# Order of the layer-norm statistics and the aggregation add within the Vector engine's node step

A Trainium2 kernel in raw Bass, reviewed for correctness before it was run.

## The reference

~~~python
import numpy as np
import jax
import jax.numpy as jnp
def _softmax(x, axis=-1):
    return jax.nn.softmax(x, axis=axis)
def _gelu(x):
    return jax.nn.gelu(x, approximate=True)
def _silu(x):
    return jax.nn.silu(x)
def _sigmoid(x):
    return jax.nn.sigmoid(x)
def _layernorm(x, axis=-1, eps=1e-05):
    m = jnp.mean(x, axis=axis, keepdims=True)
    v = jnp.var(x, axis=axis, keepdims=True)
    return (x - m) / jnp.sqrt(v + eps)
def _scatter_add(tgt, idx, src, axis=0):
    return tgt.at[idx].add(src)
def _segment_sum(src, seg, n):
    return jax.ops.segment_sum(src, seg, n)
kernel_name = 'mk_gnn_resnorm_d2_gnn_r64_dd279e'
def setup_inputs(seed: int=0):
    np.random.seed(seed)
    _w = jnp.asarray
    def _rec_inputs():
        import jax
        import jax.numpy as jnp
        _gk = jax.random.key(seed)
        x = -0.0002117 + 1 * jax.random.normal(jax.random.fold_in(_gk, 1), (10000, 512), jnp.float32)
        src = jax.random.randint(jax.random.fold_in(_gk, 2), (5000,), 0, 10000, jnp.int32)
        dst = jnp.minimum((10000 * jax.random.uniform(jax.random.fold_in(_gk, 3), (5000,)) ** 2.0).astype(jnp.int32), 9999)
        _o = jnp.argsort(dst, stable=True)
        src = src[_o]
        dst = dst[_o]
        edge_type_2 = jax.random.randint(jax.random.fold_in(_gk, 12), (5000,), 0, 2, jnp.int32)
        return (x, src, dst, edge_type_2)
    x, src, dst, edge_type_2 = _rec_inputs()
    def _L0_gnn_setup():
        import jax, jax.numpy as jnp
        import numpy as np
        N_NODES = 50000
        N_EDGES = 150000
        D_IN = 512
        D_OUT = 512
        LN_EPS = 1e-05
        key = jax.random.key(seed)
        k_x, k_e, k_ws, k_wn = jax.random.split(key, 4)
        x = jax.random.normal(k_x, (N_NODES, D_IN), dtype=jnp.float32)
        edge_index = jax.random.randint(k_e, (2, N_EDGES), 0, N_NODES, dtype=jnp.int64)
        scale = 1.0 / np.sqrt(D_IN)
        w_self = jax.random.normal(k_ws, (D_OUT, D_IN), dtype=jnp.float32) * scale
        w_neigh = jax.random.normal(k_wn, (D_OUT, D_IN), dtype=jnp.float32) * scale
        bias = jnp.zeros((D_OUT,), dtype=jnp.float32)
        gamma = jnp.ones((D_OUT,), dtype=jnp.float32)
        beta = jnp.zeros((D_OUT,), dtype=jnp.float32)
        return {'x': x, 'edge_index': edge_index, 'w_self': w_self, 'w_neigh': w_neigh, 'bias': bias, 'gamma': gamma, 'beta': beta}
    _L0_gnn_all = _L0_gnn_setup()
    _L0_gnn_in = {k: v for k, v in _L0_gnn_all.items() if k in ('w_self', 'w_neigh', 'bias', 'gamma', 'beta')}
    del _L0_gnn_all
    def _L1_gnn_setup():
        import jax, jax.numpy as jnp
        import numpy as np
        NUM_RELATIONS = 2
        NUM_BASES = 30
        HIDDEN = 512
        N_NODES = 10000
        N_EDGES = 2500
        def rgcn_gate_layer(x, row, col, edge_type, basis, att, gate_w, root, bias):
            H = x.shape[1]
            w = jnp.einsum('rb,bio->rio', att, basis)
            x_j = x[col]
            msgs = []
            for r in range(NUM_RELATIONS):
                gate = jax.nn.sigmoid(x_j @ gate_w[r, :, 0])
                msgs.append(gate[:, None] * x_j @ w[r])
            msg = jnp.where((edge_type == 0)[:, None], msgs[0], msgs[1])
            agg = jax.ops.segment_sum(msg, row, num_segments=x.shape[0])
            return agg + x @ root + bias
        key = jax.random.key(seed)
        ks = jax.random.split(key, 16)
        H, R, B = (HIDDEN, NUM_RELATIONS, NUM_BASES)
        bound = 1.0 / np.sqrt(B * H)
        u = lambda k, shape: jax.random.uniform(k, shape, jnp.float32, -bound, bound)
        inp = {'x': jax.random.normal(ks[0], (N_NODES, H), jnp.float32), 'edge_index': jax.random.randint(ks[1], (2, N_EDGES), 0, N_NODES, jnp.int32), 'edge_type': jax.random.randint(ks[2], (N_EDGES,), 0, R, jnp.int32), 'basis1': u(ks[3], (B, H, H)), 'att1': u(ks[4], (R, B)), 'gate_w1': u(ks[5], (R, H, 1)), 'root1': u(ks[6], (H, H)), 'bias1': u(ks[7], (H,)), 'basis2': u(ks[8], (B, H, H)), 'att2': u(ks[9], (R, B)), 'gate_w2': u(ks[10], (R, H, 1)), 'root2': u(ks[11], (H, H)), 'bias2': u(ks[12], (H,))}
        return inp
    _L1_gnn_all = _L1_gnn_setup()
    _L1_gnn_in = {k: v for k, v in _L1_gnn_all.items() if k in ('basis1', 'att1', 'gate_w1', 'root1', 'bias1', 'basis2', 'att2', 'gate_w2', 'root2', 'bias2')}
    del _L1_gnn_all
    return {'x': x, 'src': src, 'dst': dst, 'edge_type_2': edge_type_2, 'L0_gnn_w_self': _L0_gnn_in['w_self'], 'L0_gnn_w_neigh': _L0_gnn_in['w_neigh'], 'L0_gnn_bias': _L0_gnn_in['bias'], 'L0_gnn_gamma': _L0_gnn_in['gamma'], 'L0_gnn_beta': _L0_gnn_in['beta'], 'L1_gnn_basis1': _L1_gnn_in['basis1'], 'L1_gnn_att1': _L1_gnn_in['att1'], 'L1_gnn_gate_w1': _L1_gnn_in['gate_w1'], 'L1_gnn_root1': _L1_gnn_in['root1'], 'L1_gnn_bias1': _L1_gnn_in['bias1'], 'L1_gnn_basis2': _L1_gnn_in['basis2'], 'L1_gnn_att2': _L1_gnn_in['att2'], 'L1_gnn_gate_w2': _L1_gnn_in['gate_w2'], 'L1_gnn_root2': _L1_gnn_in['root2'], 'L1_gnn_bias2': _L1_gnn_in['bias2']}
def reference(x, src, dst, edge_type_2, L0_gnn_w_self, L0_gnn_w_neigh, L0_gnn_bias, L0_gnn_gamma, L0_gnn_beta, L1_gnn_basis1, L1_gnn_att1, L1_gnn_gate_w1, L1_gnn_root1, L1_gnn_bias1, L1_gnn_basis2, L1_gnn_att2, L1_gnn_gate_w2, L1_gnn_root2, L1_gnn_bias2):
    import jax
    import jax.numpy as jnp
    def _L0_gnn_ref(x, edge_index, w_self, w_neigh, bias, gamma, beta):
        import jax, jax.numpy as jnp
        import numpy as np
        N_NODES = 50000
        N_EDGES = 150000
        D_IN = 512
        D_OUT = 512
        LN_EPS = 1e-05
        n = x.shape[0]
        s, d = (edge_index[0], edge_index[1])
        agg = jax.ops.segment_sum(x[s], d, num_segments=n)
        cnt = jax.ops.segment_sum(jnp.ones(s.shape[0], x.dtype), d, num_segments=n)
        agg = agg / jnp.maximum(cnt, 1.0)[:, None]
        h = x @ w_self.T + agg @ w_neigh.T + bias
        mu = jnp.mean(h, axis=-1, keepdims=True)
        var = jnp.mean(jnp.square(h - mu), axis=-1, keepdims=True)
        hn = (h - mu) * jax.lax.rsqrt(var + LN_EPS) * gamma + beta
        return jax.nn.relu(hn)
    def _L1_gnn_ref(x, edge_index, edge_type, basis1, att1, gate_w1, root1, bias1, basis2, att2, gate_w2, root2, bias2):
        import jax, jax.numpy as jnp
        import numpy as np
        NUM_RELATIONS = 2
        NUM_BASES = 30
        HIDDEN = 512
        N_NODES = 10000
        N_EDGES = 2500
        def rgcn_gate_layer(x, row, col, edge_type, basis, att, gate_w, root, bias):
            H = x.shape[1]
            w = jnp.einsum('rb,bio->rio', att, basis)
            x_j = x[col]
            msgs = []
            for r in range(NUM_RELATIONS):
                gate = jax.nn.sigmoid(x_j @ gate_w[r, :, 0])
                msgs.append(gate[:, None] * x_j @ w[r])
            msg = jnp.where((edge_type == 0)[:, None], msgs[0], msgs[1])
            agg = jax.ops.segment_sum(msg, row, num_segments=x.shape[0])
            return agg + x @ root + bias
        row, col = (edge_index[0], edge_index[1])
        h = jax.nn.relu(rgcn_gate_layer(x, row, col, edge_type, basis1, att1, gate_w1, root1, bias1))
        out = rgcn_gate_layer(h, row, col, edge_type, basis2, att2, gate_w2, root2, bias2)
        return out
    edge_index = jnp.stack([src, dst])
    x = _layernorm(x + _L0_gnn_ref(x, edge_index, L0_gnn_w_self, L0_gnn_w_neigh, L0_gnn_bias, L0_gnn_gamma, L0_gnn_beta), axis=-1)
    x = _layernorm(x + _L1_gnn_ref(x, edge_index, edge_type_2, L1_gnn_basis1, L1_gnn_att1, L1_gnn_gate_w1, L1_gnn_root1, L1_gnn_bias1, L1_gnn_basis2, L1_gnn_att2, L1_gnn_gate_w2, L1_gnn_root2, L1_gnn_bias2), axis=-1)
    return x
_drawn_inputs = setup_inputs
def setup_inputs(seed=0):
    import zlib
    import numpy as np
    out = dict(_drawn_inputs(seed))
    spreads = {'L0_gnn_bias': (0.0, 0.1), 'L0_gnn_gamma': (1.0, 0.2), 'L0_gnn_beta': (0.0, 0.1)}
    factors = {'L1_gnn_basis1': 8.0,
     'L1_gnn_att1': 8.0,
     'L1_gnn_gate_w1': 40.414,
     'L1_gnn_root1': 8.0,
     'L1_gnn_bias1': 24.339,
     'L1_gnn_basis2': 8.0,
     'L1_gnn_att2': 8.0,
     'L1_gnn_gate_w2': 64.0,
     'L1_gnn_root2': 7.26,
     'L1_gnn_bias2': 8.0}
    for name, (base, spread) in spreads.items():
        noise = np.random.default_rng([zlib.crc32(name.encode()), seed]).standard_normal(out[name].shape)
        drawn = base * np.exp(spread * noise) if base else spread * noise
        out[name] = jnp.asarray(drawn.astype(out[name].dtype))
    for name, factor in factors.items():
        out[name] = (out[name] * factor).astype(out[name].dtype)
    return out
~~~

## The kernel before

This version passed the check below.

Parts that the change does not touch are left out, as marked.

~~~python
from contextlib import ExitStack
import numpy as np
import concourse.bass as bass
from concourse import mybir
F32 = mybir.dt.float32
F32R = mybir.dt.float32r
BF16 = mybir.dt.bfloat16
I32 = mybir.dt.int32
ALU = mybir.AluOpType
ACT = mybir.ActivationFunctionType
P = 128
D = 512
KC = D // P
PAIR = 2 * P
LN_EPS = 1e-5
RELATIONS = 2
NODES = 10000
NODE_TILES = -(-NODES // P)
NODE_STEPS = -(-NODES // PAIR)
LAST_ROWS = NODES - (NODE_TILES - 1) * P
EDGES = 5000
ET = 40
EP = EDGES // ET
EDGE_STEPS_0 = -(-EDGES // PAIR)
EDGE_STEPS = EDGE_STEPS_0 + 1
POS_TILES = 2 * EDGE_STEPS
POSITIONS = POS_TILES * P
NO_EDGE = float(1 << 20)
BASES = 30
QUARTERS = 4
BP = BASES * QUARTERS
CHUNK_Q = 4
CHUNKS = P // CHUNK_Q
SORT_ITER = 8
SORT_TILES = ET // SORT_ITER
CLASSES = (NODE_TILES, RELATIONS * NODE_TILES)
PROLOGUE_CHUNKS = (20, 2)
EDGE_CHUNKS = CHUNKS - PROLOGUE_CHUNKS[0]
NODE_CHUNKS = CHUNKS - PROLOGUE_CHUNKS[1]
# ... lines 40 to 52 left out
SORTS = range(2)
CHUNKS_BEFORE = 4
LOOK_SLOTS = 3
def prologue(nc, m):
    with ExitStack() as ctx:
        inner = ctx.enter_context(ExitStack())
        def sb(name, shape, dt):
            return ctx.enter_context(nc.sbuf_tensor(name, shape, dt))
# ... lines 61 to 63 left out
        def sem(name):
            mine.append(ctx.enter_context(nc.semaphore(name)))
# ... lines 66 to 138 left out
        def for_pool(name):
            return [m.ctx.enter_context(nc.semaphore(f"{name}{s}")) for s in SORTS]
# ... lines 141 to 174 left out
        def _(sp):
# ... lines 176 to 197 left out
            for c in range(2):
                sp.wait_ge(mixed, first + c - 1)
                load_chunk(sp, m, 1, c, c, chunk_in)
                made_rows_out(first - 2 + c, c)
            for c in range(2):
                sp.wait_ge(bank_copied, first + c + 3)
                store_made(sp, m, 1, c, c, made_stored)
            for c in range(2):
# ... lines 206 to 258 left out
        def _(pe):
            pe.sem_inc(bank_copied, 2)
            def basis_chunk(n, c, basis=0):
                pe.wait_ge(chunk_in[c], 8 * (n - c) + 16)
                pe.wait_ge(bank_copied, n + 1)
                basis_group(nc, m, basis, c, 6 + c).then_inc(mixed, 1)
            def histogram_tile(s, t, first=False):
                return nc.tensor.matmul(ps_count[s],
                                        one_low[s][:, bass.ds(t, 1), :].rearrange("p a b -> p (a b)"),
# ... lines 268 to 310 left out
            for s in SORTS:
                if s == 0:
                    basis_chunk(PROLOGUE_CHUNKS[0], 0, 1)
                pe.wait_ge(put_ready[s], 1)
                def put_tile(t, first=False):
                    slot = one_slot[s][:, bass.ds(t, 1), :].rearrange("p a b -> p (a b)")
                    return nc.tensor.matmul(ps_put[s], slot,
# ... lines 318 to 354 left out
        def _(dve):
# ... lines 356 to 362 left out
            for s in SORTS:
# ... lines 364 to 375 left out
                v.scalar_tensor_tensor(out=key[s][:], in0=klass[s][:], scalar=float(P), in1=low[s][:],
                                       op0=ALU.mult, op1=ALU.add).then_inc(keys_ready[s], 1)
            dve.wait_ge(const_ready, 1)
            chain(v.tensor_scalar(part_int[:], part_int[:], QUARTERS - 1, None, ALU.bitwise_and))
# ... lines 380 to 437 left out
            for s in SORTS:
                chain(v.tensor_tensor(pos[s][:], base[s][:], rank[s][:], ALU.add))
                chain(v.tensor_copy(pos_i[s][:], pos[s][:]))
                v.tensor_scalar(tile_i[s][:], pos_i[s][:], 7, None, ALU.logical_shift_right)
                v.tensor_scalar(vals[s][:, 0, :], key[s][:], 1.0, None, ALU.add)
                v.tensor_copy(vals[s][:, 1, :], pay[s][:])
                chain(v.tensor_scalar(slot_i[s][:], pos_i[s][:], P - 1, None, ALU.bitwise_and))
                v.tensor_copy(vals_hi[s][:], vals[s][:])
                v.tensor_copy(tile_f[s][:], tile_i[s][:])
                chain(v.tensor_copy(slot_f[s][:], slot_i[s][:]))
                v.tensor_tensor(vals_lo[s][:], vals[s][:], vals_hi[s][:], ALU.subtract)
                v.tensor_tensor(one_slot[s], deep(iota_b[0:EP, 0:P], ET), wide(slot_f[s][:], P), ALU.is_equal)
                chain(v.tensor_tensor(one_tile[s], deep(iota_b[0:EP, 0:POS_TILES], ET),
                                      wide(tile_f[s][:], POS_TILES), ALU.is_equal))
                for h, part in enumerate((vals_hi[s], vals_lo[s])):
                    for k in range(2):
                        done = v.tensor_tensor(put[s][:, :, h, k, :], one_tile[s], wide(part[:, k, :], POS_TILES),
                                               ALU.mult)
                done.then_inc(put_ready[s], 1)
            def masks(s):
                dve.wait_ge(put_done[s], 1)
                v.tensor_copy(keys_out[s][:, 1:], ps_put[s][:, 2 * POS_TILES:3 * POS_TILES])
                chain(v.tensor_copy(payloads[s][:], ps_put[s][:, 3 * POS_TILES:]))
                v.tensor_tensor(m.row_of[s][:], ps_put[s][:, POS_TILES:2 * POS_TILES], payloads[s][:], ALU.add)
                v.tensor_tensor(keys_out[s][:, 1:], ps_put[s][:, 0:POS_TILES], keys_out[s][:, 1:], ALU.add
                                ).then_inc(keys_out_ready[s], 1)
                dve.wait_ge(keys_turned[s], 1)
# ... lines 465 to 468 left out
            for s in SORTS:
                n = CLASSES[s]
                v.tensor_scalar(empty[:, 0:n], hist[s][:, 0:n], 0.0, NO_EDGE, ALU.is_equal, ALU.mult)
                chain(v.tensor_tensor(last[:, 0:n], start[s][:, 0:n], hist[s][:, 0:n], ALU.add))
                chain(v.scalar_tensor_tensor(out=last[:, 0:n], in0=last[:, 0:n], scalar=-1.0, in1=empty[:, 0:n],
                                             op0=ALU.add, op1=ALU.add))
                chain(v.tensor_copy(m.last_edge[s][:, 0:n], last[:, 0:n]))
            chain(v.tensor_scalar(m.per_edge[:], hist[0][:, 0:NODE_TILES], 1.0, None, ALU.max))
            v.reciprocal(m.per_edge[:], m.per_edge[:])
            dve.wait_ge(bias_in, 16 * (2 * len(m.biases) + 2))
            v.tensor_copy(m.row_pick[:], m.row_pick_f[:])
            chain(v.tensor_copy(m.bias_rows[:], bias_f))
            v.tensor_tensor(m.bias_rows[32:33], bias_f[32:33], m.bias_rows[32:33].bitcast(F32), ALU.subtract
                            ).then_inc(bias_split, 1)
            masks(1)
        inner.close()
        clear(nc, mine)
def shared(nc, ctx, m):
    def sb(name, shape, dt):
        return ctx.enter_context(nc.sbuf_tensor(name, shape, dt))
    m.psum = ctx.enter_context(nc.psum_tensor("psum", [P, 8, 512], F32))
# ... lines 490 to 505 left out
    m.e_rows_in, m.edges_in = [[[ctx.enter_context(nc.semaphore(f"{name}{kind}_{i}")) for i in range(ring)]
                                for kind, ring in enumerate(rings)]
                               for name, rings in (("e_rows_in", (4, 4, 4)), ("edges_in", (2, 3, 3)))]
    m.key_d = [nc.dram_tensor(f"key_d{s}", [EDGES], F32).ap() for s in range(2)]
    m.low_d = [nc.dram_tensor(f"low_d{s}", [EDGES], BF16).ap() for s in range(2)]
    m.same_d = [nc.dram_tensor(f"same_d{s}", [POSITIONS], BF16).ap() for s in range(2)]
class At:
    def __init__(self, ring, j, o, early=False):
        self.ring, self.j, self.o, self.early = ring, j, o, early
    def back(self, k):
        return At(self.ring, self.j, self.o - k, self.early)
    def count(self, per=1, more=0):
        return per * self.ring * self.j + (per * (self.o + 1) + more)
    def index(self, per=1, more=0):
        return per * self.ring * self.j + (per * self.o + more)
    def slot(self, n):
# ... lines 522 to 524 left out
    def within(self, steps):
        return not isinstance(self.j, int) or 0 <= self.ring * self.j + self.o < steps
    def is_step(self, n):
        return isinstance(self.j, int) and self.ring * self.j + self.o == n
def sweep(eng, ring, full, steps, skew, step, early=0, after_early=None):
    loops = full // ring
    for o in range(ring):
        step(At(ring, 0, o, ring * early > o))
    for lo, hi in ((1, min(early, loops)), (max(early, 1), loops)):
        if lo < hi:
            with eng.Fori(lo, hi) as j:
                for o in range(ring):
                    step(At(ring, j, o, lo < early))
        if lo < early and after_early:
            after_early()
    for o in range(loops * ring, steps + skew):
# ... lines 541 to 544 left out
def product(nc, m, out, slot, c, w_hi, w_lo, bias):
    if bias is not None:
        nc.tensor.matmul(out, m.row_pick[:], m.bias_rows[:, bias, :], start=True, stop=False)
    for k in range(KC):
        hi = m.x_hi[:, slot, k, c * P:(c + 1) * P]
        lo = m.x_lo[:, slot, k, c * P:(c + 1) * P]
        nc.tensor.matmul(out, hi, w_hi(k), start=(bias is None and k == 0), stop=False)
        nc.tensor.matmul(out, hi, w_lo(k), start=False, stop=False)
        done = nc.tensor.matmul(out, lo, w_hi(k), start=False, stop=(k == KC - 1))
# ... lines 554 to 574 left out
def layer(nc, m, kind, source, out, table, edge_weights=None):
# ... lines 576 to 580 left out
    steps, full = NODE_STEPS, NODES // PAIR
    norm = kind != 1
    x_ring, g_ring = (6, 2) if kind == 0 else (3, 3)
    store_lag = (6, 4, 5)[kind]
    positions = PAIR * e_steps
    e_early, n_early = (EDGE_CHUNKS // e_ring, NODE_CHUNKS // n_ring) if kind == 0 else (0, 0)
    with ExitStack() as ctx:
        inner = ctx.enter_context(ExitStack())
        mine = []
        def sem(what):
            mine.append(ctx.enter_context(nc.semaphore(f"layer{kind}_{what}")))
# ... lines 592 to 618 left out
        added = sem("added")
        squared = sem("squared")
        stat_step = sem("stat_step")
        var_ready = sem("var_ready")
        std_ready = sem("std_ready")
        norm_ready = sem("norm_ready")
        normed = sem("normed")
        gained = sem("gained")
        shifted = sem("shifted")
        resid_squared = sem("resid_squared")
        ready = sem("ready")
        result, result_ring = (m.y, 2) if kind == 0 else (m.t, 3)
# ... lines 631 to 645 left out
        NEXT_STEPS = range(1, 5)
# ... lines 647 to 649 left out
        def rows_of(ap, now):
            if tiles(now) == 1:
                return ap[full * PAIR:NODES, :].unsqueeze(1), LAST_ROWS, 1
            block_rows = ap[0:full * PAIR, :].rearrange("(q c p) o -> q p c o", c=2, p=P)
            return block_rows[bass.ds(now.index(), 1)].rearrange("a p c o -> (a p) c o"), P, 2
        def gathered(now):
            per = 16 * 2 * relations
# ... lines 657 to 665 left out
        def _(sp):
# ... lines 667 to 672 left out
            def edge_step(at):
                if at.within(EDGE_CHUNKS):
                    sp.wait_ge(basis_done, at.count())
                    load_chunk(sp, m, 0, at.slot(2), at.index(1, PROLOGUE_CHUNKS[0]), basis_in)
                now = at.back(1)
                if now.within(EDGE_CHUNKS):
                    sp.wait_ge(basis_copied, now.count())
                    store_made(sp, m, 0, now.slot(2), now.index(1, PROLOGUE_CHUNKS[0]), basis_stored)
            if kind == 0:
                sweep(sp, e_ring, EDGE_CHUNKS, EDGE_CHUNKS, 1, edge_step)
            sp.wait_ge(e_turned, e_steps + e_ring)
            def step(at):
                now = at
                if now.within(steps):
# ... lines 687 to 689 left out
                    if now.early:
                        sp.wait_ge(basis_done, now.count(1, EDGE_CHUNKS))
                        load_chunk(sp, m, 1, now.slot(2), now.index(1, PROLOGUE_CHUNKS[1]), basis_in)
                now = at.back(2)
                if kind == 2 and now.within(steps):
                    rows, p, c = rows_of(m.x1, now)
                    if now.is_step(0):
                        sp.wait_ge(e_lo_ready, e_steps + 1)
                    sp.wait_ge(added, now.count())
                    sp.dma_start(m.y[0:p, now.slot(2), 0:c], rows).then_inc(extra_in[now.slot(2)], 16)
                if at.early and not at.is_step(0):
                    made_rows_out(at.back(1))
                now = at.back(store_lag)
                if now.within(steps):
                    rows, p, c = rows_of(out, now)
                    sp.wait_ge(ready, now.count())
                    sp.dma_start(rows, result[0:p, now.slot(result_ring), 0:c]
                                 ).then_inc(stored[now.slot(result_ring)], 16)
                if next_edge and at.is_step(0):
                    sp.wait_ge(edge_lo, 1)
                    if kind == 0:
# ... lines 711 to 713 left out
            def made_rows_out(now):
                sp.wait_ge(basis_copied, now.count(1, EDGE_CHUNKS))
                store_made(sp, m, 1, now.slot(2), now.index(1, PROLOGUE_CHUNKS[1]), basis_stored)
            sweep(sp, n_ring, full, steps, store_lag, step, n_early, lambda: made_rows_out(At(n_ring, n_early, -1)))
            for slot in range(result_ring):
# ... lines 719 to 723 left out
        def _(pool):
            def edge_step(now):
# ... lines 726 to 728 left out
                pool.wait_ge(e_turned, now.count())
                nc.gpsimd.tensor_copy(m.index[:, 2 * slot:2 * slot + 2],
                                      m.row_of[s][:, bass.ds(now.index(2), 2)]).then_inc(e_index_ready, 1)
                pool.wait_ge(e_index_ready, now.count())
                pool.sem_inc(e_index_seen, 1)
                for c in range(2):
                    index = m.index[:, 2 * slot + c:2 * slot + c + 1]
                    pool.indirect_dma_start(out=m.x[:, slot, c, :], out_offset=None, in_=source,
                                            in_offset=bass.IndirectOffsetOnAxis(ap=index, axis=0),
                                            bounds_check=NODES - 1, oob_is_err=False).then_inc(e_rows_in[slot], 16)
            sweep(pool, e_ring, e_steps, e_steps, 0, edge_step)
            all_edges_stored(pool)
            def gathers(now):
# ... lines 742 to 744 left out
                for r in range(relations):
                    done = nc.gpsimd.tensor_copy(
                        m.index[:, 4 * slot + 2 * r:4 * slot + 2 * r + n],
                        m.last_edge[s][:, bass.ds(now.index(2, r * NODE_TILES), n)])
                if kind == 0:
                    done = nc.gpsimd.memset(m.g[:, 0, slot], 0.0)
# ... lines 751 to 753 left out
                for r in range(relations):
                    for c in range(n):
                        at_index = 4 * slot + 2 * r + c
                        pool.indirect_dma_start(
                            out=edge_sums(slot)[:, r, c, :], out_offset=None, in_=table[0:positions],
                            in_offset=bass.IndirectOffsetOnAxis(ap=m.index[:, at_index:at_index + 1], axis=0),
                            bounds_check=positions - 1, oob_is_err=False).then_inc(edges_in[slot], 16)
            def step(at):
                if at.within(steps):
                    gathers(at)
                now = at.back(3)
                if kind == 0 and now.within(steps):
                    slot, n = now.slot(3), tiles(now)
                    pool.wait_ge(normed, now.count())
                    nc.gpsimd.tensor_tensor(m.t[:, slot, 0:n], m.t[:, slot, 0:n], deep(m.gamma_b[:], n), ALU.mult
                                            ).then_inc(gained, 1)
            sweep(pool, n_ring, full, steps, 3, step)
        @block.tensor
        def _(pe):
# ... lines 773 to 779 left out
            def edge_step(at):
                now = at.back(1)
                if now.within(e_steps):
                    if gated:
# ... lines 784 to 790 left out
                relation = 0
                now = at.back(3)
                if now.within(e_steps):
                    pe.wait_ge(e_lo_ready, now.count(1, 1))
                    pe.wait_ge(e_copied, now.count())
                    if gated:
                        relation = (now.index() >= pairs_0) * KC
                def chunk_of(w, k):
                    if not gated:
                        return w[:, k, :]
                    return w[:, bass.ds(relation + k, 1), :].rearrange("p a o -> p (a o)")
                for c in range(2):
                    if now.within(e_steps):
                        done = product(nc, m, m.product(now.slot(2))[:, c, :], now.slot(2), c,
                                       lambda k: chunk_of(we_hi, k), lambda k: chunk_of(we_lo, k), None)
                    if at.early and c == 0:
                        pe.wait_ge(basis_in[at.slot(2)], at.uses(2, 16))
                        pe.wait_ge(e_summed, at.count())
# ... lines 809 to 815 left out
            def step(at):
                now = at
                if now.within(steps):
                    pe.wait_ge(rows_in[now.slot(x_ring)], now.uses(x_ring, 16))
                    pe.wait_ge(lo_ready, now.count())
                    if kind == 0:
                        pe.wait_ge(basis_copied,
                                   now.index(1, EDGE_CHUNKS) if now.early else EDGE_CHUNKS + NODE_CHUNKS)
                    done = transposes(nc, m, m.x[:, now.slot(x_ring)], now.slot(2), tiles(now))
                    done.then_inc(turned, 1)
                now = at.back(1)
                if now.within(steps):
                    if now.is_step(0):
# ... lines 829 to 832 left out
                for c in range(2):
                    if now.within(steps) and c < tiles(now):
                        done = product(nc, m, m.product(now.slot(2))[:, c, :], now.slot(2), c,
                                       lambda k: m.w_node_hi[:, k, :], lambda k: m.w_node_lo[:, k, :], kind)
                    if at.early and c == 0:
                        pe.wait_ge(basis_in[at.slot(2)], at.uses(2, 16, 16 * (EDGE_CHUNKS // 2)))
                        pe.wait_ge(lo_ready, at.count(1, 1))
# ... lines 840 to 844 left out
        def _(dve):
# ... lines 846 to 848 left out
            if kind == 0:
                v.memset(m.sum4[:], 0.0)
                v.memset(m.sq4[:], 0.0)
            v.memset(m.sums[:, 1, :, PAIR - 1:PAIR], 0.0).then_inc(zeroed, 1)
            if edge_weights:
                dve.wait_ge(edge_hi, 1)
                v.tensor_tensor(we_lo[:, 0:KC], we_in[:, 0:KC], we_hi[:, 0:KC].bitcast(F32), ALU.subtract
                                ).then_inc(edge_lo, 1)
            else:
# ... lines 858 to 869 left out
            def edge_step(at):
                now = at.back(2)
                if now.within(e_steps):
                    slot = now.slot(2)
                    dve.wait_ge(e_turned, now.count(1, e_ring))
                    dve.wait_ge(e_lo_ready, now.count())
                    for k in range(KC):
                        done = v.tensor_tensor_scan(m.sums[:, slot, k, :],
                                                    m.same[s][:, bass.ds(now.index(PAIR), PAIR)],
                                                    m.turned(slot)[:, k, :], m.sums[:, 1 - slot, k, PAIR - 1:PAIR],
                                                    ALU.mult, ALU.add)
                    done.then_inc(e_summed, 1)
                if gated and at.within(e_steps):
                    slot = at.slot(e_ring)
                    relation = (at.index() >= pairs_0) * D
                    dve.wait_ge(e_rows_in[slot], at.uses(e_ring, 32))
                    for c in range(2):
                        done = v.scalar_tensor_tensor(out=m.g[:, 0, slot % 2, c, :], in0=m.x[:, slot, c, :],
                                                      scalar=1.0, in1=m.gate_b[:, bass.ds(relation, D)],
                                                      op0=ALU.mult, op1=ALU.mult,
                                                      accum_out=m.logits[:, slot, c:c + 1])
                    done.then_inc(e_logits_ready, 1)
                if now.within(e_steps):
                    slot = now.slot(2)
                    dve.wait_ge(e_hi_ready, now.count())
                    v.tensor_tensor(m.x_lo[:, slot], m.sums[:, slot], m.x_hi[:, slot].bitcast(F32),
                                    ALU.subtract).then_inc(e_lo_ready, 1)
                if at.early:
                    copy_made(at, 0)
                if at.is_step(3):
                    dve.wait_ge(node_hi, 1)
                    v.tensor_tensor(m.w_node_lo[:], m.w_node_stage[:], m.w_node_hi[:].bitcast(F32), ALU.subtract
                                    ).then_inc(node_lo, 1)
            if kind == 0:
                for slot in range(2):
                    dve.sem_inc(basis_stored[slot], 64)
            sweep(dve, e_ring, e_steps, e_steps, 2, edge_step, e_early)
            dve.sem_inc(lo_ready, 2)
            dve.sem_inc(added, 2)
            for slot in range(result_ring):
                dve.sem_inc(stored[slot], 16)
            dve.sem_inc(norm_ready, 1)
            if kind == 0:
                dve.sem_inc(rows_free, n_ring)
            dve.wait_ge(e_lo_ready, e_steps + 1)
            def step(at):
                first, second = at.back(3), at.back(5)
                stats = norm and (first.within(steps) or (kind == 0 and second.within(steps)))
                if stats:
                    if first.within(steps):
                        dve.wait_ge(squared, first.count())
                    if kind == 0 and second.within(steps):
                        dve.wait_ge(resid_squared, second.count())
                    past = at.back(1).slot(2)
                    turn = first.index()
                    dve.wait_ge(norm_ready, turn + 1)
                    v.tensor_scalar(m.neg_mean[:], m.sum4[:, past], -1.0 / D, None, ALU.mult)
                    v.tensor_scalar(m.mean_sq[:], m.sq4[:, past], 1.0 / D, LN_EPS, ALU.mult, ALU.add
                                    ).then_inc(stat_step, 1)
                    dve.wait_ge(stat_step, 3 * turn + 1)
                    v.tensor_tensor(m.var[:], m.neg_mean[:], m.neg_mean[:], ALU.mult).then_inc(stat_step, 1)
                    dve.wait_ge(stat_step, 3 * turn + 2)
                    v.tensor_tensor(m.var[:], m.mean_sq[:], m.var[:], ALU.subtract).then_inc(var_ready, 1)
                now = at.back(2)
                if now.within(steps):
                    slot, n, t = now.slot(2), tiles(now), now.slot(3)
                    if now.is_step(0):
                        all_edges_stored(dve)
                    dve.wait_ge(multiplied, now.count(1, 2))
                    dve.wait_ge(edges_in[now.slot(g_ring)], gathered(now))
                    edge_rows = edge_sums(now.slot(g_ring))
                    product_of, sums = m.product(slot), m.t[:, t]
                    if kind == 0:
                        for c in range(n):
                            done = v.scalar_tensor_tensor(
                                out=sums[:, c, :], in0=edge_rows[:, 0, c, :],
                                scalar=m.per_edge[:, bass.ds(now.index(2, c), 1)], in1=product_of[:, c, :],
                                op0=ALU.mult, op1=ALU.add, accum_out=m.sum4[:, at.slot(2), c:c + 1])
                        done.then_inc(added, 1)
                    else:
                        dve.wait_ge(stored[t], now.uses(3, 16))
                        v.tensor_tensor(sums[:, 0:n], product_of[:, 0:n], edge_rows[:, 0, 0:n], ALU.add
                                        ).then_inc(part_added, 1)
                        dve.wait_ge(part_added, now.count(kind, 1 - kind))
                        if kind == 1:
                            v.tensor_tensor(sums[:, 0:n], sums[:, 0:n], edge_rows[:, 1, 0:n], ALU.add
                                            ).then_inc(added, 1)
                        else:
                            v.tensor_tensor(sums[:, 0:n], sums[:, 0:n], edge_rows[:, 1, 0:n], ALU.add
                                            ).then_inc(part_added, 1)
                            dve.wait_ge(part_added, now.count(2))
                            dve.wait_ge(extra_in[slot], now.uses(2, 16))
                            for c in range(n):
                                done = v.scalar_tensor_tensor(
                                    out=sums[:, c, :], in0=sums[:, c, :], scalar=1.0, in1=m.y[:, slot, c, :],
                                    op0=ALU.mult, op1=ALU.add, accum_out=m.sum4[:, at.slot(2), c:c + 1])
                            done.then_inc(added, 1)
                if stats:
                    dve.wait_ge(std_ready, first.count())
                    v.reciprocal(m.rstd[:, at.slot(2)], m.std[:]).then_inc(stat_step, 1)
                    dve.wait_ge(stat_step, 3 * turn + 3)
                    v.tensor_tensor(m.shift[:, at.slot(2)], m.neg_mean[:], m.rstd[:, at.slot(2)], ALU.mult
                                    ).then_inc(norm_ready, 1)
                now = at.back(4)
                if kind == 0 and now.within(steps):
                    slot, n = now.slot(3), tiles(now)
                    dve.wait_ge(gained, now.count())
                    v.tensor_tensor(m.t[:, slot, 0:n], m.t[:, slot, 0:n], deep(m.beta_b[:], n), ALU.add
                                    ).then_inc(shifted, 1)
                    dve.wait_ge(shifted, now.count())
                    dve.wait_ge(stored[now.slot(2)], now.uses(2, 16))
                    for c in range(n):
                        done = v.scalar_tensor_tensor(
                            out=m.y[:, now.slot(2), c, :], in0=m.t[:, slot, c, :], scalar=0.0,
                            in1=m.x[:, now.slot(n_ring), c, :], op0=ALU.max, op1=ALU.add,
                            accum_out=m.sum4[:, at.slot(2), 2 + c:3 + c])
                    done.then_inc(rows_free, 1)
                if at.early:
                    copy_made(at, EDGE_CHUNKS)
                now = at
                if now.within(steps):
                    slot, n = now.slot(2), tiles(now)
                    dve.wait_ge(hi_ready, now.count())
                    v.tensor_tensor(m.x_lo[:, slot, :, 0:n * P], m.turned(slot)[:, :, 0:n * P],
                                    m.x_hi[:, slot, :, 0:n * P].bitcast(F32), ALU.subtract).then_inc(lo_ready, 1)
                if next_edge and any(at.is_step(n) for n in NEXT_STEPS):
                    part = at.o - NEXT_STEPS[0]
                    k = slice(2 * part, 2 * part + 2)
                    dve.wait_ge(edge_hi, part + 1 + len(edge_weights or ()))
                    v.tensor_tensor(we_lo[:, k], we_in[:, k], we_hi[:, k].bitcast(F32), ALU.subtract
                                    ).then_inc(edge_lo, 1)
            sweep(dve, n_ring, full, steps, 5 if kind == 0 else 3, step, n_early)
        @block.scalar
        def _(act):
            act.sem_inc(e_copied, 2)
            for slot in range(e_ring):
                act.sem_inc(e_stored[slot], 16)
            if edge_weights:
                act.wait_ge(edge_w_in, 16)
                nc.scalar.copy(we_hi[:, 0:KC], we_in[:, 0:KC]).then_inc(edge_hi, 1)
            def edge_step(at):
                now = at.back(2)
                if now.within(e_steps):
                    slot = now.slot(2)
# ... lines 1014 to 1016 left out
                now = at
                if gated and now.within(e_steps):
                    slot = now.slot(e_ring)
                    act.wait_ge(e_logits_ready, now.count())
# ... lines 1021 to 1026 left out
                    done.then_inc(e_scaled, 1)
                now = at.back(4)
                if now.within(e_steps):
                    slot = now.slot(e_ring)
# ... lines 1031 to 1033 left out
                    act.wait_ge(e_copied, now.count(1, 2))
                    act.dma_start(table_rows[bass.ds(now.index(), 1)].rearrange("a p c o -> (a p) c o"),
                                  m.t[:, slot]).then_inc(e_stored[slot], 16)
                if at.is_step(3):
# ... lines 1038 to 1041 left out
            def step(at):
                now = at
                if now.within(steps):
# ... lines 1045 to 1047 left out
                    nc.scalar.copy(m.x_hi[:, slot, :, 0:n * P], m.turned(slot)[:, :, 0:n * P]).then_inc(hi_ready, 1)
                if next_edge and any(at.is_step(n) for n in NEXT_STEPS):
                    part = at.o - NEXT_STEPS[0]
                    if part == 0:
                        act.wait_ge(edge_w_in, 16 * (RELATIONS + len(edge_weights or ())))
                        act.wait_ge(edge_lo, 1)
                    nc.scalar.copy(we_hi[:, 2 * part:2 * part + 2], we_in[:, 2 * part:2 * part + 2]
                                   ).then_inc(edge_hi, 1)
                first, second = at.back(3), at.back(5)
                if norm and (first.within(steps) or (kind == 0 and second.within(steps))):
                    act.wait_ge(var_ready, first.count())
                    nc.scalar.activation(m.std[:], m.var[:], ACT.Sqrt).then_inc(std_ready, 1)
                if kind and at.within(steps):
                    if at.is_step(0):
                        act.wait_ge(node_lo, 1)
                    else:
                        act.wait_ge(added, at.index(1, 2 + 1 - g_ring))
                    nc.scalar.copy(edge_sums(at.slot(g_ring)), m.zeros[:].unsqueeze(2).unsqueeze(3).to_broadcast(
                        [P, RELATIONS, 2, D])).then_inc(cleared, 1)
                now = at.back(2)
                if now.within(steps):
                    slot, n = now.slot(3), tiles(now)
# ... lines 1070 to 1074 left out
                    else:
                        for c in range(n):
                            done = nc.scalar.activation(m.junk[:, c, :], m.t[:, slot, c, :], ACT.Square,
                                                        accum_out=m.sq4[:, at.slot(2), c:c + 1])
                        done.then_inc(squared, 1)
                now = at.back(3)
                if norm and now.within(steps):
                    slot, n = now.slot(3), tiles(now)
                    act.wait_ge(norm_ready, first.count(1, 1))
                    for c in range(n):
                        done = nc.scalar.activation(m.t[:, slot, c, :], m.t[:, slot, c, :], ACT.Identity,
                                                    bias=m.shift[:, at.slot(2), c:c + 1],
                                                    scale=m.rstd[:, at.slot(2), c:c + 1])
                    done.then_inc(normed if kind == 0 else ready, 1)
                now = at.back(5)
                if kind == 0 and now.within(steps):
                    slot, n = now.slot(2), tiles(now)
                    act.wait_ge(norm_ready, first.count(1, 1))
                    for c in range(n):
                        done = nc.scalar.activation(m.y[:, slot, c, :], m.y[:, slot, c, :], ACT.Identity,
                                                    bias=m.shift[:, at.slot(2), 2 + c:3 + c],
                                                    scale=m.rstd[:, at.slot(2), 2 + c:3 + c])
                    done.then_inc(ready, 1)
                now = at.back(4)
                if kind == 0 and now.within(steps):
                    slot, n = now.slot(2), tiles(now)
                    act.wait_ge(rows_free, now.count(1, n_ring))
                    for c in range(n):
                        done = nc.scalar.activation(m.junk[:, 2 + c, :], m.y[:, slot, c, :], ACT.Square,
                                                    accum_out=m.sq4[:, at.slot(2), 2 + c:3 + c])
                    done.then_inc(resid_squared, 1)
            sweep(act, n_ring, full, steps, 5 if kind == 0 else 3, step)
        inner.close()
        clear(nc, mine)
def main_buffers(nc, ctx, m):
    def sb(name, shape, dt):
        return ctx.enter_context(nc.sbuf_tensor(name, shape, dt))
# ... lines 1112 to 1117 left out
    m.g = sb("edge_rows", [P, RELATIONS, 2, 2, D], F32)
    m.index = sb("index", [P, 12], I32)
    m.w_edge_stage = sb("w_edge_stage", [P, RELATIONS * KC, D], F32)
    m.w_node_stage = m.g[:, 1].rearrange("p s c o -> p (s c) o")
# ... lines 1122 to 1127 left out
    m.junk = sb("junk_squares", [P, 4, D], BF16)
    m.sum4, m.sq4, m.rstd, m.shift = (sb(f"stats{i}", [P, 2, 4], F32) for i in range(4))
    m.neg_mean, m.mean_sq, m.var, m.std = (sb(f"moments{i}", [P, 4], F32) for i in range(4))
    m.turned = lambda slot: m.psum[:, 2 * slot:2 * slot + 2, :].rearrange("p b (k r) -> p (b k) r", r=PAIR)
    m.product = lambda slot: m.psum[:, 4 + 2 * slot:6 + 2 * slot, :]
def gnn_kernel(nc, x, src, dst, edge_type, w_self_T, w_neigh_T, bias, gamma, beta, basis1, att1, gate_w1, root1, bias1,
               basis2, att2, gate_w2, root2, bias2, out):
    m = Shared()
    with ExitStack() as ctx:
# ... lines 1137 to 1141 left out
        m.w_made = [nc.dram_tensor(f"w_made{i}", [RELATIONS, D, D], F32).ap() for i in range(2)]
        m.x1 = nc.dram_tensor("x1", [NODES, D], F32).ap()
        m.h = nc.dram_tensor("h", [NODES, D], F32).ap()
        table = nc.dram_tensor("edge_table", [POSITIONS, D], F32).ap()
# ... lines 1146 to 1152 left out
def kernel(x, src, dst, edge_type_2, L0_gnn_w_self, L0_gnn_w_neigh, L0_gnn_bias, L0_gnn_gamma, L0_gnn_beta,
# ... lines 1154 to 1170 left out
    for name, array in arrays.items():
        array = np.ascontiguousarray(array)
        launch[f"in_{name}"] = array
        args[name] = nc.dram_tensor(f"in_{name}", array.shape, mybir.dt.from_np(array.dtype), kind="ExternalInput").ap()
    out = nc.dram_tensor("out_rows", (NODES, D), F32, kind="ExternalOutput").ap()
# ... lines 1176 to 1179 left out
~~~

## The change

The node sweep is a software pipeline, and the Vector engine began each trip by waiting for the Scalar engine's sums of squares before it did the add for a later node tile. The change moves the first half of the statistics (mean, mean square, variance) behind that add, directly before the reciprocal and shift. The add can then run as soon as its product and gathered rows are there, while the Scalar engine finishes its squares. The arithmetic and the semaphore totals stay the same.

~~~diff
--- before.py
+++ after.py
@@ -912,25 +912,8 @@
             if kind == 0:
                 dve.sem_inc(rows_free, n_ring)
             dve.wait_ge(e_lo_ready, e_steps + 1)
             def step(at):
-                first, second = at.back(3), at.back(5)
-                stats = norm and (first.within(steps) or (kind == 0 and second.within(steps)))
-                if stats:
-                    if first.within(steps):
-                        dve.wait_ge(squared, first.count())
-                    if kind == 0 and second.within(steps):
-                        dve.wait_ge(resid_squared, second.count())
-                    past = at.back(1).slot(2)
-                    turn = first.index()
-                    dve.wait_ge(norm_ready, turn + 1)
-                    v.tensor_scalar(m.neg_mean[:], m.sum4[:, past], -1.0 / D, None, ALU.mult)
-                    v.tensor_scalar(m.mean_sq[:], m.sq4[:, past], 1.0 / D, LN_EPS, ALU.mult, ALU.add
-                                    ).then_inc(stat_step, 1)
-                    dve.wait_ge(stat_step, 3 * turn + 1)
-                    v.tensor_tensor(m.var[:], m.neg_mean[:], m.neg_mean[:], ALU.mult).then_inc(stat_step, 1)
-                    dve.wait_ge(stat_step, 3 * turn + 2)
-                    v.tensor_tensor(m.var[:], m.mean_sq[:], m.var[:], ALU.subtract).then_inc(var_ready, 1)
                 now = at.back(2)
                 if now.within(steps):
                     slot, n, t = now.slot(2), tiles(now), now.slot(3)
                     if now.is_step(0):
@@ -963,8 +946,25 @@
                                 done = v.scalar_tensor_tensor(
                                     out=sums[:, c, :], in0=sums[:, c, :], scalar=1.0, in1=m.y[:, slot, c, :],
                                     op0=ALU.mult, op1=ALU.add, accum_out=m.sum4[:, at.slot(2), c:c + 1])
                             done.then_inc(added, 1)
+                first, second = at.back(3), at.back(5)
+                stats = norm and (first.within(steps) or (kind == 0 and second.within(steps)))
+                if stats:
+                    if first.within(steps):
+                        dve.wait_ge(squared, first.count())
+                    if kind == 0 and second.within(steps):
+                        dve.wait_ge(resid_squared, second.count())
+                    past = at.back(1).slot(2)
+                    turn = first.index()
+                    dve.wait_ge(norm_ready, turn + 1)
+                    v.tensor_scalar(m.neg_mean[:], m.sum4[:, past], -1.0 / D, None, ALU.mult)
+                    v.tensor_scalar(m.mean_sq[:], m.sq4[:, past], 1.0 / D, LN_EPS, ALU.mult, ALU.add
+                                    ).then_inc(stat_step, 1)
+                    dve.wait_ge(stat_step, 3 * turn + 1)
+                    v.tensor_tensor(m.var[:], m.neg_mean[:], m.neg_mean[:], ALU.mult).then_inc(stat_step, 1)
+                    dve.wait_ge(stat_step, 3 * turn + 2)
+                    v.tensor_tensor(m.var[:], m.mean_sq[:], m.var[:], ALU.subtract).then_inc(var_ready, 1)
                 if stats:
                     dve.wait_ge(std_ready, first.count())
                     v.reciprocal(m.rstd[:, at.slot(2)], m.std[:]).then_inc(stat_step, 1)
                     dve.wait_ge(stat_step, 3 * turn + 3)
~~~

## The check

The check is the build for the chip, then a run in the instruction-level simulator with its race detector on. The run must end, and the outputs must be finite and agree with the reference within bounds. The ways it can end:

A. it passes
B. a data race: two accesses to the same memory (SBUF, PSUM or DRAM) that nothing orders, a PSUM bank conflict among them
C. a semaphore race: a wait that different increments can meet, or an increment or clear that is not ordered with a wait and can change what the wait sees
D. deadlock or hang: instructions wait on each other for ever, whether the build finds the cycle, the simulator stops, or the run times out
E. NaN or inf turns up in an output or on the way
F. wrong values: finite, but they differ from the reference by more than the check allows
G. a read of memory that was never written or still holds another tile's data, or an access out of bounds
H. the build refuses the kernel: no space, an operand or instruction that the hardware rules do not allow, or a check of the builder such as low-precision accumulation
I. the chip stops the program with an error

## The review, before the run

Write `a` for the trip number. In the new order, DVE trip `a` does add(a-2), then the statistics for first = a-3 and second = a-5, then the residual for a-4, then `x_lo` for a. Kind 1 has `norm` false, so only kinds 0 and 2 change.

**Deadlock.**
- add(a-2) waits for `multiplied` (PE trip a-1) and `edges_in` (Pool trip a-2). In kind 2 it also waits for `stored[t]` of a-5 and `extra_in`.
- The visible waits behind these reach back only to DVE trip a-1 or earlier. None needs the statistics of trip a.
- ACT trip a waits for `var_ready` of a-3, which now comes after add(a-2). That add needs only ACT trips before a.
- No cycle found.

**Semaphore counts.** `stat_step` still rises by 3 per turn, and `norm_ready`, `var_ready` and `added` by 1. Each wait keeps its number. Safe.

**`sum4`.**
- add(a-2) writes half `a%2`. The statistics of trip a read half `(a-1)%2`, so there is no overlap.
- Half `a%2` was last read at trip a-1, and `dve.wait_ge(stat_step, 3 * turn + 1)` in that trip closes the read.
- The values read in trip a are still covered by the `squared` and `resid_squared` waits, which moved along with the reads. Safe.

**`sq4`, `std`, `var`, `neg_mean`.** ACT overwrites a `sq4` half only after a later `var_ready`. `neg_mean` keeps its `norm_ready` guard. Safe.

**`m.t` in kind 2.** `dve.wait_ge(stored[t], now.uses(3, 16))` stands directly before the add. Safe.

**`m.t` in kind 0.** This is the place that deserves the least trust.
- The ring has 3 slots. add(a-2) writes slot (a-2)%3, the slot of node a-5.
- The last reader of node a-5 is the residual `scalar_tensor_tensor` with `in0=m.t[:, slot, c, :]`, in DVE trip a-1. Its completion is signalled by `done.then_inc(rows_free, 1)`.
- Kind 0 has no `stored` wait before the add.
- Before the change, trip a opened with `dve.wait_ge(resid_squared, second.count())` for second = a-5. ACT raises `resid_squared` only after `act.wait_ge(rows_free, now.count(1, n_ring))`. So that wait also proved that the residual had finished reading the slot.
- After the change the add comes before that wait. The first case is trip 5: add(3) writes slot 0, and residual(0) read slot 0 in trip 4.

Other waits between the residual in trip a-1 and the add in trip a could close this:
- `hi_ready` of a-1 is raised at the start of ACT trip a-1, before ACT looks at `rows_free`.
- `multiplied` of a-2 rests on `lo_ready` of a-2, from DVE trip a-2.
- `edges_in` of a-2 comes from a Pool trip that does not follow this residual.
- `shifted` and `gained` of a-5 precede the residual.
- `copy_made` in the early trips waits on PE work that does not follow the residual, and the last trips do not have it.

None covers the read. Only program order on DVE separates it from the overwrite.

**Whether program order counts.** The Trainium skill's Vector engine page says that the drain between DVE instructions does not make a same-engine read-after-write safe. This pair is a write after a read.

The kernel itself guards such pairs elsewhere. `dve.wait_ge(norm_ready, turn + 1)`, with its seed `dve.sem_inc(norm_ready, 1)`, appears to protect only DVE's own earlier read of `neg_mean`. `chain(v.tensor_copy(m.last_edge[s]...))` protects `last` from its next overwrite. This suggests that the detector asks for a semaphore here.

**Numerics, shapes, space.** Operands, dtypes and allocations are unchanged. If DVE runs in order, the values are the same.

Chances: A 0.27, B 0.66, C 0.02, D 0.02, E 0.00, F 0.02, G 0.01, H 0.00, I 0.00.

Forecast: B.

## The result

The version failed with a data race.

~~~text
RaceCondition: Single-core race (core 0)
WRITE(t_rows) without proper synchronization with prior op READ(t_rows) which is DVE instruction #492, but this WRITE is only synchronized with DVE instructions through #491.
Prior Instruction I-4161 : DVE TensorScalarPtr wait:S[layer0_stored0]>=16 out=[dt.float32@sums_set:[[2048, 128], [1, 512]], dt.float32@stats0_set+2:[[8, 128], [1, 1]]] in=[dt.float32@t_rows_set:[[4096, 128], [1, 512]], 0, dt.float32@x_rows_set:[[6144, 128], [1, 512]]] op0=AluOpType.max reverse0=False op1=AluOpType.add reverse1=False apply_transpose=False is_tensor_scalar_addr=False is_scalar_tensor_tensor=True is_tensor_tensor_scan=False negate_second_output=False 
Current Instruction I-4172 : DVE TensorScalarPtr wait:S[edges_in0_1]>=64 out=[dt.float32@t_rows_set:[[4096, 128], [1, 512]], dt.float32@stats0_set+4:[[8, 128], [1, 1]]] in=[dt.float32@edge_rows_set+1024:[[4096, 128], [1, 512]], dt.float32@per_edge_set+6:[[79, 128], [1, 1]], dt.float32@psum_set+3072:[[4096, 128], [1, 512]]] op0=AluOpType.mult reverse0=False op1=AluOpType.add reverse1=False apply_transpose=False is_tensor_scalar_addr=False is_scalar_tensor_tensor=True is_tensor_tensor_scan=False negate_second_output=False 
~~~

## The repair

A later version passed the same check. Against the failing version:

~~~diff
--- before.py
+++ after.py
@@ -917,18 +917,20 @@
                 if now.within(steps):
                     slot, n, t = now.slot(2), tiles(now), now.slot(3)
                     if now.is_step(0):
                         all_edges_stored(dve)
                     dve.wait_ge(multiplied, now.count(1, 2))
                     dve.wait_ge(edges_in[now.slot(g_ring)], gathered(now))
                     edge_rows = edge_sums(now.slot(g_ring))
                     product_of, sums = m.product(slot), m.t[:, t]
                     if kind == 0:
+                        if at.back(5).within(steps):
+                            dve.wait_ge(rows_free, at.back(5).count(1, n_ring))
                         for c in range(n):
                             done = v.scalar_tensor_tensor(
                                 out=sums[:, c, :], in0=edge_rows[:, 0, c, :],
                                 scalar=m.per_edge[:, bass.ds(now.index(2, c), 1)], in1=product_of[:, c, :],
                                 op0=ALU.mult, op1=ALU.add, accum_out=m.sum4[:, at.slot(2), c:c + 1])
                         done.then_inc(added, 1)
                     else:
                         dve.wait_ge(stored[t], now.uses(3, 16))
                         v.tensor_tensor(sums[:, 0:n], product_of[:, 0:n], edge_rows[:, 0, 0:n], ALU.add
~~~

## Why

**The fault.** The node step of layer 0 uses `m.t` as a ring of three slots, and the add writes `sums = m.t[:, t]` with `t = now.slot(3)`. Trip `a` of the node step adds node a-2, so it overwrites the slot of node a-5. The last reader of that slot on the Vector engine is the residual instruction of trip a-1, with `in0=m.t[:, slot, c, :]`. The kind 0 branch has no wait of its own for that read.

**What ordered it before the change.** Trip `a` opened with `dve.wait_ge(resid_squared, second.count())` for node a-5. The Scalar engine raises `resid_squared` only after `act.wait_ge(rows_free, now.count(1, n_ring))`. The residual raises `rows_free` through `done.then_inc(rows_free, 1)`. So a wait meant for the squares also proved that the slot had been read. Moving the statistics block below the add put that proof after the overwrite.

**The two instructions in the message.**

- The prior one is `op0=AluOpType.max`, `op1=AluOpType.add`, reading `t_rows_set` and `x_rows_set` at offset 0 and accumulating at `stats0_set+2`. Column 2 of half 0 is c = 0 of a residual in an even trip. With `wait:S[layer0_stored0]>=16` and slot 0 throughout, this is the residual of node 0, in trip 4.
- The current one takes its scalar from `per_edge_set+6`. The code picks column `now.index(2, c)`, so with c = 0 the node is 3 and the trip is 5.
- The other operands of the current one agree. `stats0_set+4` is half 1, an odd trip. `psum_set+3072` is the product of slot 1. `edges_in0_1]>=64` is the second use of gather slot 1, at 32 per use.
- Node 3 writes slot 3 % 3 = 0, the slot that node 0's residual read. This is the first trip in which an add meets an earlier residual's slot.

The message says the write is synchronized only through DVE instruction #491, while the read is #492. That fits the last proof of completion being `dve.wait_ge(shifted, now.count())`, which stands just before the residual and covers the beta add. No line shown names #491, so that identification is an inference.

**The repair.** Both added lines serve the fault:

- `dve.wait_ge(rows_free, at.back(5).count(1, n_ring))` waits for the semaphore that the residual of node a-5 raises. `rows_free` is seeded with `n_ring`. For trip 5 the wait is for n_ring + 1, the value reached when node 0's last residual instruction completes.
- `if at.back(5).within(steps):` leaves out trips 0 to 4, where there is no earlier residual to wait for.

This cures the fault: the overwrite now waits for completion of the read itself. It adds no cycle, because the residual stands in trip a-1 of the same engine's stream. The statistics block stays where the failing version put it, so the overlap that the change sought is kept. Kind 2 needs nothing, since its branch waits on `stored[t]` before the add.

**Not settled.** The message names one pair, so nothing is known of later trips of the failing version. In the passing run of the repaired version the check found no other fault.

## On a chip

A wrong value on a chip seems unlikely but is not excluded: the Trainium skill's TensorE page says the Vector queue is strict first in, first out, and in the code `x_lo` of trip 4 also stands between the read and the overwrite. The Vector engine page measures a stale read after a write on one engine, but gives no measurement of a write after a read between two instructions, and nothing shown was run on a chip.

## The review in hindsight

The review forecast B and named the pair the tool reported: "add(3) writes slot 0, and residual(0) read slot 0 in trip 4." The deciding step was to ask what else the moved wait had proved, and to follow `resid_squared` back through the Scalar engine to `rows_free`. It then tried other waits between the two instructions instead of stopping at the first suspicion. It passed over the `edge_hi` wait, which in trip 4 can also stand there; the Scalar engine raises `edge_hi` in its trip before it looks at `rows_free`, so that wait does not cover the read either.

One flaw is that several of those closures, among them those for `copy_made` and for the Pool trip behind `edges_in`, rest partly on lines that are left out, yet they are stated as facts. The tool's message bears them out for the pair it reports. The 0.27 left on A came from doubt whether the detector accepts program order on one engine; the guards on `neg_mean` and on `last`, which the review quotes, already pointed to no.

## What to carry to other kernels

When a block with waits is moved later in an engine's stream, list for each wait everything it proved, including what it proved through another engine, and check whether any instruction that now runs ahead of it relied on that. In a ring buffer, name for each engine the last reader of the slot being overwritten and find the wait that proves that reader complete. In this checker, program order on the Vector engine did not order a write after an earlier read; the direct cure was to wait on the semaphore the reader already raises.
